# A change to a kernel

A Trainium2 kernel in raw Bass. Each change is traced through the code before it is run; then its result is given, and at the end why.

## The inputs

From the reference program:

~~~python
kernel_name = 'mk_flamingo_gated_d1_seqx_r4_c8a348'
~~~

The reference program's inputs, by name, type and shape:

~~~text
x: float32 [4, 512, 256]
ctx_1024: float32 [4, 512, 256]
g_xattn: float32 [1]
g_ffn: float32 [1]
L0_xattn_wq: float32 [1024, 256]
L0_xattn_wk: float32 [1024, 256]
L0_xattn_wv: float32 [1024, 256]
L0_xattn_wo: float32 [256, 1024]
L0_ffn_shared_up: float32 [2, 128, 256]
L0_ffn_shared_down: float32 [2, 256, 128]
L0_ffn_routed_up: float32 [16, 128, 256]
L0_ffn_routed_down: float32 [16, 256, 128]
L0_ffn_router_w: float32 [16, 256]
~~~

## The kernel

This version passes the check below. Parts that the changes do not touch are left out, as marked.

~~~python
from contextlib import ExitStack
import numpy as np
from concourse import mybir
F32 = mybir.dt.float32
F32R = mybir.dt.float32r
ALU = mybir.AluOpType
ACT = mybir.ActivationFunctionType
AX_X = mybir.AxisListType.X
P = 128
B, L, D = 4, 512, 256
H, DH, W = 16, 64, 64
QUAD = 32
ROPE_BASE = 10000.0
KC = D // P
TT = L // P
G = 4
GD = G * DH
GROUPS = H // G
UNITS = B * GROUPS
CHUNKS = UNITS * G
NS, NR, TOPK = 2, 16, 4
NE = NS + NR
SENT = 8 - TOPK
EPS = 1e-5
SCALE = float(DH) ** -0.5
MASKED = -1e30
PIECE = KC * D
WPIECES = 4 * GROUPS
RAW = 4
WARM_UP = 3
BUFS = 4
ORDER = [("k", 0), ("v", 0), ("q", 0), ("k", 1), ("q", 1), ("v", 1), ("q", 2), ("k", 2), ("v", 2), ("y", 0),
         ("q", 3), ("k", 3), ("v", 3), ("y", 1), ("y", 2), ("y", 3)]
PIECE_OF = {name: i for i, name in enumerate(ORDER)}
LO_ON_V = (0, 1, 2, 4, 6, 7, 8, 10, 12, 14, 16, 18, 20)
OPENED = 5
CLOSING = 61
WEIGHT_STEPS = {5: 9, 6: 10, 7: 11, 8: 12, 9: 13, 11: 14, 13: 15, 41: 16, 45: 17, 49: 18, 51: 19, 53: 20, 55: 21}
PRELOADED = 4
def products(stationary, moving):
    (sh, sl), (mh, ml) = stationary, moving
    return ((sh, mh), (sh, ml), (sl, mh))
def build(nc, x_d, ctx_d, gx_d, gf_d, w_d, e_d, rw_d, cos_d, sin_d, mask_d, ident_d, out_d):
    with ExitStack() as ctx:
        def sb(name, shape, dt=F32):
            return ctx.enter_context(nc.sbuf_tensor(name, shape, dt))
        def sem(name):
            return ctx.enter_context(nc.semaphore(name))
        x = sb("x", [P, B, TT, D])
        wh = sb("wh", [P, NE, PIECE], F32R)
        wl = sb("wl", [P, NE, PIECE], F32R)
        raw = sb("raw", [P, RAW, PIECE])
        xTh = [sb(f"xTh{i}", [P, KC, L], F32R) for i in range(2)]
# ... lines 54 to 104 left out
        gT_d = nc.dram_tensor("gate_scratch", (B, NR, L), F32).ap()
        ring = [ctx.enter_context(nc.psum_tensor(f"ring{i}", [P, 2, L], F32)) for i in range(2)]
        psS = [ctx.enter_context(nc.psum_tensor(f"psS{i}", [P, TT, P], F32)) for i in range(2)]
        psT = ctx.enter_context(nc.psum_tensor("psT", [P, TT, P], F32))
        psO = ctx.enter_context(nc.psum_tensor("psO", [P, L], F32))
# ... lines 110 to 143 left out
        up_pe, f_gelu, f_mul = sem("up_pe"), sem("f_gelu"), sem("f_mul")
        f_hi, f_lo, down_pe = sem("f_hi"), sem("f_lo"), sem("down_pe")
        z_out, out_done = sem("z_out"), sem("out_done")
        def slot(i):
            return i if i < NE else i - NE
        def expert_piece(e):
            return WPIECES + e
# ... lines 151 to 180 left out
        transposed = {2 * p + 3: 2 * p for p in range(CHUNKS // 2)}
        experts = [(b, e) for b in range(B) for e in range(NE)]
        N = len(experts)
        after = {n: [] for n in range(N + 2)}
        for e in range(NS + PRELOADED, NE):
            after[e - PRELOADED].append(("w", expert_piece(e)))
        for b in range(B - 1):
            for e, kind in ((4, "stat"), (6, "norm_a"), (7, "norm_b"), (9, "xT"), (10, "r"), (11, "rexp"),
                            (12, "pick_a"), (13, "pick_b"), (15, "gT")):
                in_part = kind in ("stat", "norm_a", "norm_b", "xT")
                after[b * NE + e].append((kind, b + 1 + (B if in_part else 0)))
            after[b * NE + 15] += [("spread", 4 * (b + 1) + quarter) for quarter in range(4)]
        for b in range(B):
            after[b * NE + NE + 1].append(("z", b))
        in_ring = ("xT", "q", "k", "v", "y", "r", "gT")
        opening = [("k", 0), ("v", 0), ("q", 0), ("k", 1), ("q", 1), ("v", 1), ("q", 2)]
# ... lines 197 to 201 left out
        def banks(job):
            if job in ring_at:
                r = ring[ring_at[job] % 2]
                return [r[:, 0, :], r[:, 1, :]]
            if job == ("gT", 0):
                return [psS[0][:, :, :].rearrange("p t c -> p (t c)")]
            return [psT[:, :, :].rearrange("p t c -> p (t c)"),
                    psO[:, :]]
        def both_banks(job):
            return ring[ring_at[job] % 2]
        def rotated(kind, u, pair=1):
            if kind == "k":
                return 2 * u + pair + 1
            return pair + 1 if u == 0 else u + 2
        def joined(kind, u, pair=1):
            return 2 * u + pair + 1 if kind == "k" or u < 2 else u + 3
        def rotations(kind, u):
            if kind == "k" or u == 0:
                return [(rotated(kind, u, pair), slice(pair, pair + 1)) for pair in range(2)]
            return [(rotated(kind, u), slice(0, 2))]
        def released(job):
            kind, n = job
            return {"xT": (xT_lo, n + 1), "q": (qk_mul[0], rotated("q", n)), "k": (qk_mul[1], rotated("k", n)),
                    "v": (v_out, n + 1), "y": (y_out, n + 1),
                    "r": (r_sub, n + 1), "gT": (gT_out, n + 1)}[kind]
        def fillings(u):
            return u // 2 + 1
        def side(j):
            return 0 if j < B else (j - B) % 2
        def wait_w_lo(eng, i):
            on_v = sum(n <= i for n in LO_ON_V)
            if i in LO_ON_V:
                eng.wait_ge(w_lo_v, on_v)
            else:
                eng.wait_ge(w_lo_p, i + 1 - on_v)
        def wait_slot_free(eng, i):
            if i >= NE:
                kind, g = ORDER[slot(i)]
                eng.wait_ge(y_pe if kind == "y" else v_pe, (B - 1) * GROUPS + g + 1)
        def gated_parts(n):
            if n < NS:
                return xTh[1][:, n, :], xTl[1][:, n, :]
            return oTh[:, n % 2, :], oTl[:, n % 2, :]
        def sums(b, half):
            if b % 2:
                return ring[1][:, half, :]
            return psS[half][:, :, :].rearrange("p t c -> p (t c)")
# ... lines 249 to 251 left out
        def _(sp):
            def load_piece(i):
                if i >= RAW:
                    sp.wait_ge(w_hi, i - RAW + 1)
                    wait_w_lo(sp, i - RAW)
                src = w_d[i] if i < WPIECES else e_d[i - WPIECES]
                sp.dma_start(raw[:, i % RAW, :], src).then_inc(in_raw[i % RAW], 16)
            def load_ctx(b):
                sp.wait_ge(c_lo, b + 1)
                sp.dma_start(craw[:, :, :], ctx_d[b]).then_inc(in_ctx, 16)
            def shift_values(u):
                sp.wait_ge(v_out, u + 1)
                sp.dma_start(v_sh[W:P, u % 2, :, :], v_al[0:W, u % 2, :, :]).then_inc(v_in[u % 2], 16)
                sp.dma_start(v_sh[0:W, u % 2, 1:TT, :],
                             v_al[W:P, u % 2, 0:TT - 1, :]).then_inc(v_in[u % 2], 16)
# ... lines 267 to 299 left out
            def store(b):
                for t in range(TT):
                    sp.wait_ge(z_out, TT * b + t + 1)
                    sp.dma_start(out_d[b][:, t, :], x[:, b, t, :]).then_inc(out_done, 16)
            def do(job):
                kind, n = job
                if kind == "w" and n + RAW < WPIECES + NE:
                    load_piece(n + RAW)
                elif kind == "q" and n % GROUPS == 0 and n // GROUPS + 1 < B:
                    b = n // GROUPS + 1
                    sp.dma_start(x[:, b, :, :], x_d[b]).then_inc(in_x[b], 16)
                    load_ctx(b)
                elif kind == "v":
                    shift_values(n)
                elif kind == "spread":
                    spread_gates(n)
                elif kind == "z":
                    store(n)
            for job in [("w", 0), ("w", 1), ("w", 2), ("w", 3), ("v", 0), ("w", 4), ("w", 5), ("w", 6),
                        ("q", 0), ("v", 1), ("w", 7), ("w", 8)]:
                do(job)
            for c, jobs in steps:
                for job in jobs:
                    do(job)
            for quarter in range(4):
                do(("spread", quarter))
            for n in range(2, N + 2):
                for job in after[n]:
                    do(job)
            sp.wait_ge(out_done, 16 * TT * B)
        @block.gpsimd
        def _(pool):
            links = [0]
            def link(ins):
                links[0] += 1
                ins.then_inc(pool_link, 1)
                pool.wait_ge(pool_link, links[0])
            pool.memset(idle[:, :], 0.0).then_inc(idle_set, 1)
            pool.memset(kT[:, :, :, 0:W], 0.0)
            pool.memset(v_sh[0:W, :, 0, :], 0.0)
            pool.memset(pr[:, :, NR:], -1.0)
            pool.memset(mhalf[:, :], -0.5).then_inc(pool_init, 1)
            pool.wait_ge(pool_init, 1)
            def rotate_q(n):
                part = swap[:, 0, :, :]
                pool.wait_ge(qk_swap[0], rotated("q", n))
                link(pool.tensor_tensor(part, part, sin[:, :].unsqueeze(1).to_broadcast(part.shape),
                                        ALU.mult))
                pool.wait_ge(qk_mul[0], rotated("q", n))
                pool.tensor_tensor(qT[:, n % 2, :, :], qT[:, n % 2, :, :], part,
                                   ALU.add).then_inc(qk_rot[0], 1)
            def rotate_pair(i, n, pair):
                part = swap[:, i, pair, :]
                dst = (qT, kT)[i][:, n % 2, pair, W * i:W * i + L]
                pool.wait_ge(qk_swap[i], rotated("qk"[i], n, pair))
                link(pool.tensor_tensor(part, part, sin[:, :], ALU.mult))
                pool.wait_ge(qk_mul[i], rotated("qk"[i], n, pair))
                pool.tensor_tensor(dst, dst, part, ALU.add).then_inc(qk_rot[i], 1)
            def divide(c):
                pool.wait_ge(s_inv, c + 1)
                pool.tensor_tensor(prob[:, c % BUFS, :, :], prob[:, c % BUFS, :, :],
                                   rinv[:, c % BUFS, :].unsqueeze(2).to_broadcast([P, TT, P]),
                                   ALU.mult).then_inc(s_norm, 1)
            def do(job):
                kind, n = job
                if kind == "w" and n not in LO_ON_V:
                    pool.wait_ge(w_hi, n + 1)
                    pool.tensor_tensor(wl[:, slot(n), :], raw[:, n % RAW, :],
                                       wh[:, slot(n), :].bitcast(F32),
                                       ALU.subtract).then_inc(w_lo_p, 1)
                elif kind == "ctx":
                    pool.wait_ge(c_hi, n + 2)
                    pool.tensor_tensor(xTl[1][:, :, :], craw[:, :, :], xTh[1][:, :, :].bitcast(F32),
                                       ALU.subtract).then_inc(c_lo, 1)
                elif kind == "stat":
                    pool.wait_ge(ln_stat, n + 1)
                    if n:
                        pool.wait_ge(ln_norm, n)
                    power = pool.tensor_tensor(rstd[:, :], vare[:, :], mhalf[:, :], ALU.pow)
                    if n == 0:
                        power.then_inc(ln_rstd, 1)
                        return
                    link(power)
                    pool.tensor_tensor(shift[:, :], nmean[:, :], rstd[:, :], ALU.mult).then_inc(ln_rstd, 1)
            do(("stat", 0))
            pool.wait_ge(ln_norm, 1)
            do(("w", 3))
            pool.wait_ge(in_rope, 32)
            rotate_pair(1, 0, 0)
            rotate_pair(1, 0, 1)
            rotate_pair(0, 0, 0)
            rotate_pair(0, 0, 1)
            do(("w", 5))
            divide(0)
            rotate_pair(1, 1, 0)
            divide(1)
            rotate_pair(0, 1, 0)
            rotate_pair(0, 1, 1)
            divide(2)
            rotate_pair(1, 1, 1)
            divide(3)
            for c, jobs in steps:
                u, k = divmod(c, G)
                if k == 1 and u + 1 < UNITS:
                    rotate_q(u + 1)
                if k == 2 and u + 1 < UNITS:
                    rotate_pair(1, u + 1, 0)
                divide(c - 1)
                if k == 2 and u + 1 < UNITS:
                    rotate_pair(1, u + 1, 1)
                for job in jobs:
                    do(job)
            for c in range(CLOSING - 1, CHUNKS):
                divide(c)
            for n in range(2, N + 2):
                for job in after[n]:
                    do(job)
        @block.scalar
        def _(act):
            def round_bank_pair(dst, job, ready, done):
                act.wait_ge(ready, job[1] + 1)
                two = banks(job)
                if job in ring_at:
                    act.activation(dst[:, :, :], both_banks(job)[:, :, :], ACT.Copy).then_inc(done, 1)
                else:
                    act.activation(dst[:, 0, :], two[0], ACT.Copy)
                    act.activation(dst[:, 1, :], two[1], ACT.Copy).then_inc(done, 1)
            def gelu(n):
                act.wait_ge(up_pe, n + 1)
                if n >= 2:
                    act.wait_ge(f_lo, n - 1)
                act.activation(act_g[:, n % 2, :], ring[0][:, n % 2, :],
                               ACT.Gelu).then_inc(f_gelu, 1)
            def round_gated(n):
                b, e = experts[n]
                if e < NS:
                    act.wait_ge(f_gelu, n + 1)
                else:
                    act.wait_ge(f_mul, b * NR + e - NS + 1)
                if n < NS:
                    act.wait_ge(v_pe, UNITS)
                elif n < NS + 2:
                    act.wait_ge(y_pe, UNITS)
                else:
                    act.wait_ge(down_pe, 2 * (n - 1))
                src = act_g if e < NS else act_f
                act.activation(gated_parts(n)[0], src[:, n % 2, :], ACT.Copy).then_inc(f_hi, 1)
            def expert(n):
                if 1 <= n <= N:
                    round_gated(n - 1)
                if n < N:
                    gelu(n)
            def do(job):
                kind, n = job
                if kind == "w":
                    act.wait_ge(in_raw[n % RAW], 16 * (n // RAW + 1))
                    wait_slot_free(act, n)
                    act.activation(wh[:, slot(n), :], raw[:, n % RAW, :], ACT.Copy).then_inc(w_hi, 1)
                elif kind == "ctx" and n == 0:
                    for kc in range(KC):
                        act.wait_ge(in_ctx0[kc], 16)
                        act.activation(xTh[1][:, kc, :], craw[:, kc, :], ACT.Copy).then_inc(c_hi, 1)
                elif kind == "ctx":
                    act.wait_ge(in_ctx, 16 * n)
                    act.wait_ge(v_pe, GROUPS * n)
                    act.activation(xTh[1][:, :, :], craw[:, :, :], ACT.Copy).then_inc(c_hi, 1)
                elif kind == "xT":
                    round_bank_pair(xTh[side(n)], job, xT_pe, xT_hi)
                elif kind == "v":
                    act.wait_ge(v_pe, n + 1)
                    if n >= 2:
                        act.wait_ge(oT_pe, 2 * (n - 1))
                        act.wait_ge(v_in[n % 2], 32 * (fillings(n) - 1))
                    act.activation(v_al[:, n % 2, :, :].rearrange("p t d -> p (t d)"),
                                   both_banks(job)[:, :, :].rearrange("p a n -> p (a n)"),
                                   ACT.Copy).then_inc(v_out, 1)
                elif kind == "expert":
                    expert(n)
                elif kind == "rexp":
                    act.wait_ge(r_sub, n + 1)
                    act.activation(lexp[:, :, :], lex[:, :, :], ACT.Exp).then_inc(r_exp, 1)
                elif kind in ("norm_a", "norm_b"):
                    normalise(n, kind)
            def normalise(j, kind):
                act.wait_ge(ln_rstd, j + 1)
                act.wait_ge(xT_pe, j)
                for t in range(TT // 2) if kind == "norm_a" else range(TT // 2, TT):
                    last = act.activation(xn[:, t, :], x[:, j % B, t, :], ACT.Identity,
                                          bias=shift[:, t:t + 1], scale=rstd[:, t:t + 1])
                if kind == "norm_b":
                    last.then_inc(ln_norm, 1)
            def softmax_numerator(c):
                act.wait_ge(s_max, c + 1)
                if c >= BUFS:
                    act.wait_ge(p_pe, c - BUFS + 1)
                for t in range(TT):
                    last = act.activation(prob[:, c % BUFS, t, :], sneg[c % BUFS][:, t, :], ACT.Exp,
                                          bias=nmax[:, c % 4, t:t + 1], scale=-1.0,
                                          accum_out=rsum[:, c % 4, t:t + 1])
                last.then_inc(s_exp, 1)
            def copy_transposed(c):
                act.wait_ge(p_pe, c + 1)
                if c >= 4:
                    act.wait_ge(oT_pe, c // 2 - 1)
                act.activation(pT[:, c % 4, :, :], psT[:, :, :], ACT.Copy).then_inc(p_out, 1)
            def round_att(p):
                act.wait_ge(oT_pe, p + 1)
                if p >= 2:
                    act.wait_ge(y_pe, p // 2)
                act.activation(oTh[:, p % 2, :], psO[:, :], ACT.Copy).then_inc(oT_hi, 1)
            for job in (("w", 0), ("ctx", 0), ("w", 1), ("w", 2), ("w", 3), ("xT", 0), ("w", 4), ("w", 5),
                        ("v", 0), ("w", 6)):
                do(job)
            act.wait_ge(in_const, consts)
            act.activation(tg[:, :], gates_in[:, :], ACT.Tanh).then_inc(tg_done, 1)
            act.activation(rw_parts[:, :, 0, :], rw[:, :, :], ACT.Copy).then_inc(rw_hi, 1)
            softmax_numerator(0)
            softmax_numerator(1)
            do(("w", 7))
            do(("v", 1))
            copy_transposed(0)
            copy_transposed(1)
            softmax_numerator(2)
            softmax_numerator(3)
            do(("w", 8))
            round_att(0)
            softmax_numerator(4)
            for c, jobs in steps:
                if c in transposed:
                    copy_transposed(transposed[c])
                if c in attended:
                    round_att(attended[c])
                softmax_numerator(c)
                if c in transposed:
                    copy_transposed(transposed[c] + 1)
                for job in jobs:
                    do(job)
            copy_transposed(58)
            softmax_numerator(61)
            copy_transposed(59)
            do(("rexp", 0))
            round_att(29)
            softmax_numerator(62)
            copy_transposed(60)
            softmax_numerator(63)
            copy_transposed(61)
            expert(0)
            round_att(30)
            copy_transposed(62)
            expert(1)
            copy_transposed(63)
            expert(2)
            for job in after[2]:
                do(job)
            round_att(31)
            expert(3)
            for job in after[3]:
                do(job)
            for n in range(4, N + 2):
                expert(n)
                for job in after[n]:
                    do(job)
        @block.vector
        def _(dve):
            links = [0]
            def link(ins):
                links[0] += 1
                ins.then_inc(dve_link, 1)
                dve.wait_ge(dve_link, links[0])
            def rest_bank_pair(dst, hi, job, hi_done, done):
                dve.wait_ge(hi_done, job[1] + 1)
                two = banks(job)
                if job in ring_at:
                    dve.tensor_tensor(dst[:, :, :], both_banks(job)[:, :, :], hi[:, :, :].bitcast(F32),
                                      ALU.subtract).then_inc(done, 1)
                else:
                    dve.tensor_tensor(dst[:, 0, :], two[0], hi[:, 0, :].bitcast(F32), ALU.subtract)
                    dve.tensor_tensor(dst[:, 1, :], two[1], hi[:, 1, :].bitcast(F32),
                                      ALU.subtract).then_inc(done, 1)
            def statistics(j):
# ... lines 580 to 585 left out
                    if j == 0 and t % 2 == 0:
                        dve.wait_ge(in_x0[t // 2], 16)
                    last = dve.bn_stats(stats[:, t, :], x[:, b, t, :])
                link(last)
                for t in range(TT):
                    last = dve.bn_aggr(mv[:, t, :], stats[:, t, :])
                link(last)
                if j:
                    dve.tensor_scalar(nmean[:, :], mv[:, :, 0], -1.0, None, ALU.mult)
                dve.tensor_scalar(vare[:, :], mv[:, :, 1], EPS, None, ALU.add).then_inc(ln_stat, 1)
            def normalise_first():
                dve.wait_ge(ln_rstd, 1)
                for t in range(TT):
                    last = dve.tensor_scalar(xn[:, t, :], x[:, 0, t, :], mv[:, t, 0:1],
                                             rstd[:, t:t + 1], ALU.subtract, ALU.mult)
                last.then_inc(ln_norm, 1)
            def rotate(job, pair=None):
                kind, u = job
                i = "qk".index(kind)
                if u == 0:
                    dve.wait_ge(in_rope, 32)
                else:
                    dve.wait_ge(qk_rot[i], joined(kind, u - 1))
                if u >= 2:
                    dve.wait_ge(s_pe, G * (u - 1))
                dst = qT[:, u % 2, :, :] if kind == "q" else kT[:, u % 2, :, W:]
                for done, pairs in rotations(kind, u):
                    if pair is not None and pair != pairs.start:
                        continue
                    part = both_banks(job)[:, pairs, :]
                    dve.wait_ge(qk_pe[i], rotated("q", u, pairs.start) if u == 0 else u + 2)
                    dve.stream_shuffle(swap[:, i, pairs, :], part,
                                       [(lane + QUAD // 2) % QUAD for lane in range(QUAD)]
                                       ).then_inc(qk_swap[i], 1)
                    dve.tensor_tensor(dst[:, pairs, :], part,
                                      cos[:, :].unsqueeze(1).to_broadcast(part.shape),
                                      ALU.mult).then_inc(qk_mul[i], 1)
            def router(b):
                job = ("r", b)
                by_parts = banks(job)[0][:, 0:2 * TT * NR].rearrange("p (t a e) -> p t a e", t=TT, a=2)
                dve.wait_ge(r_pe, b + 1)
                link(dve.tensor_copy(lex[:, :, :], by_parts[:, :, 0, :]))
                link(dve.tensor_tensor(lex[:, :, :], lex[:, :, :], by_parts[:, :, 1, :], ALU.add))
                link(dve.tensor_reduce(lmax[:, :], lex[:, :, :], AX_X, ALU.max))
                dve.tensor_tensor(lex[:, :, :], lex[:, :, :],
                                  lmax[:, :].unsqueeze(2).to_broadcast([P, TT, NR]),
                                  ALU.subtract).then_inc(r_sub, 1)
            def pick_a(b):
                dve.wait_ge(r_exp, b + 1)
                link(dve.tensor_reduce(lsum[:, :], lexp[:, :, :], AX_X, ALU.add))
                link(dve.reciprocal(linv[:, :], lsum[:, :]))
                if b == 0:
                    dve.wait_ge(pool_init, 1)
                link(dve.tensor_tensor(pr[:, :, 0:NR], lexp[:, :, :],
                                       linv[:, :].unsqueeze(2).to_broadcast([P, TT, NR]), ALU.mult))
                for t in range(TT):
                    last = dve.max(top[:, t, :], pr[:, t, 0:NR])
                link(last)
            def pick_b(b):
                link(dve.memset(top[:, :, TOPK:8], -1.0))
                for t in range(TT):
                    last = dve.match_replace(rep[:, t, :], top[:, t, :], pr[:, t, :], -2.0)
                link(last)
                if b:
                    dve.wait_ge(gT_pe, b)
                dve.scalar_tensor_tensor(gate[:, :, :], rep[:, :, 0:NR], -1.5, pr[:, :, 0:NR],
                                         ALU.is_lt, ALU.mult).then_inc(r_gate, 1)
            def gated(n):
                b, e = experts[n]
                r = e - NS
                dve.wait_ge(f_gelu, n + 1)
                dve.wait_ge(gate_in[r], 16 * (b + 1))
                if b == 0 and r == 0:
                    dve.wait_ge(p_pe, CHUNKS)
                dve.wait_ge(f_hi, n - 1)
                dve.tensor_tensor(act_f[:, n % 2, :], act_g[:, n % 2, :], gate_bc[:, r, :],
                                  ALU.mult).then_inc(f_mul, 1)
            def rest_gated(n):
                b, e = experts[n]
                dve.wait_ge(f_hi, n + 1)
                hi, lo = gated_parts(n)
                src = act_g if e < NS else act_f
                dve.tensor_tensor(lo, src[:, n % 2, :], hi.bitcast(F32),
                                  ALU.subtract).then_inc(f_lo, 1)
            def expert(n):
                if 1 <= n <= N:
                    rest_gated(n - 1)
                if n < N and experts[n][1] >= NS:
                    gated(n)
            def do(job):
                kind, n = job
                if kind == "w" and n in LO_ON_V:
                    dve.wait_ge(w_hi, n + 1)
                    dve.tensor_tensor(wl[:, slot(n), :], raw[:, n % RAW, :],
                                      wh[:, slot(n), :].bitcast(F32), ALU.subtract
                                      ).then_inc(w_lo_v, 1)
                elif kind == "ctx" and n == 0:
                    for kc in range(KC):
                        dve.wait_ge(c_hi, kc + 1)
                        dve.tensor_tensor(xTl[1][:, kc, :], craw[:, kc, :], xTh[1][:, kc, :].bitcast(F32),
                                          ALU.subtract).then_inc(c_lo, 1)
                elif kind == "stat":
                    statistics(n)
                elif (kind, n) == ("norm", 0):
                    normalise_first()
                elif kind == "xT":
                    rest_bank_pair(xTl[side(n)], xTh[side(n)], job, xT_hi, xT_lo)
                elif kind in "qk":
                    rotate(job)
                elif kind == "y":
                    b = n // GROUPS
                    dve.wait_ge(y_pe, n + 1)
                    if n:
                        dve.wait_ge(y_out, n)
                    else:
                        dve.wait_ge(tg_done, 1)
                    dve.scalar_tensor_tensor(x[:, b, :, :].rearrange("p t d -> p (t d)"),
                                             both_banks(job)[:, :, :].rearrange("p a n -> p (a n)"),
                                             tg[:, 0:1], x[:, b, :, :].rearrange("p t d -> p (t d)"),
                                             ALU.mult, ALU.add).then_inc(y_out, 1)
                elif kind == "r":
                    router(n)
                elif kind == "pick_a":
                    pick_a(n)
                elif kind == "pick_b":
                    pick_b(n)
                elif kind == "gT":
                    dve.wait_ge(gT_pe, n + 1)
                    if n:
                        dve.wait_ge(gT_dram, 16 * n)
                    dve.tensor_copy(gT, banks(job)[0][0:NR, :]).then_inc(gT_out, 1)
                elif kind == "expert":
                    expert(n)
                elif kind == "z":
                    for t in range(TT):
                        dve.wait_ge(down_pe, 2 * NE * (n + 1) - 1 + t // 2)
                        dve.scalar_tensor_tensor(x[:, n, t, :], sums(n, t // 2)[:, t % 2 * D:t % 2 * D + D],
                                                 tg[:, 1:2], x[:, n, t, :],
                                                 ALU.mult, ALU.add).then_inc(z_out, 1)
            def score_max(c):
                dve.wait_ge(s_pe, c + 1)
                if c == 0:
                    dve.wait_ge(in_const, consts)
                if c >= BUFS:
                    dve.wait_ge(s_exp, c - BUFS + 1)
                for t in range(TT):
                    last = dve.tensor_tensor_reduce(sneg[c % BUFS][:, t, :], psS[c % 2][:, t, :],
                                                    mask[:, min(t, 1), :], -SCALE, -MASKED * 1e3,
                                                    ALU.add, ALU.min, nmax[:, c % 4, t:t + 1])
                last.then_inc(s_max, 1)
            def invert(c):
                dve.wait_ge(s_exp, c + 1)
                if c >= BUFS:
                    dve.wait_ge(s_norm, c - BUFS + 1)
                dve.reciprocal(rinv[:, c % BUFS, :], rsum[:, c % BUFS, :]).then_inc(s_inv, 1)
            def rest_att(p):
                dve.wait_ge(oT_hi, p + 1)
                dve.tensor_tensor(oTl[:, p % 2, :], psO[:, :], oTh[:, p % 2, :].bitcast(F32),
                                  ALU.subtract).then_inc(oT_lo, 1)
            for job in (("w", 0), ("ctx", 0), ("stat", 0), ("w", 1), ("w", 2), ("norm", 0)):
                do(job)
            rotate(("k", 0), 0)
            do(("xT", 0))
            rotate(("k", 0), 1)
            do(("w", 4))
            rotate(("q", 0))
            rotate(("k", 1), 0)
            score_max(0)
            score_max(1)
            rotate(("k", 1), 1)
            invert(0)
            rotate(("q", 1))
            invert(1)
            do(("w", 6))
            score_max(2)
            score_max(3)
            invert(2)
            do(("w", 7))
            invert(3)
            rest_att(0)
            score_max(4)
            score_max(5)
            rotate(("q", 2))
            do(("w", 8))
            for c, jobs in steps:
                if c == G + 3:
                    dve.wait_ge(rw_hi, 1)
                    dve.tensor_tensor(rw_parts[:, :, 1, :], rw[:, :, :],
                                      rw_parts[:, :, 0, :].bitcast(F32), ALU.subtract).then_inc(rw_lo, 1)
                if c % 2 == 0:
                    score_max(c)
                    score_max(c + 1)
                invert(c - 1)
                if c in attended:
                    rest_att(attended[c])
                for job in jobs:
                    do(job)
            invert(60)
            router(0)
            score_max(62)
            score_max(63)
            invert(61)
            rest_att(29)
            pick_a(0)
            pick_b(0)
            invert(62)
            invert(63)
            do(("y", UNITS - 2))
            do(("gT", 0))
            rest_att(30)
            expert(1)
            rest_gated(1)
            rest_att(31)
            gated(2)
            for job in after[2]:
                do(job)
            expert(3)
            do(("y", UNITS - 1))
            for job in after[3]:
                do(job)
            for n in range(4, N + 2):
                expert(n)
                for job in after[n]:
                    do(job)
        @block.tensor
        def _(pe):
            def product(out, stationary, moving, start=True, stop=True, check=False):
                n = len(stationary)
                for i, (s, m) in enumerate(zip(stationary, moving)):
                    for j, (a, b) in enumerate(products(s, m)):
                        last = pe.matmul(out, a, b, start=start and i == 0 and j == 0,
                                         stop=stop and i == n - 1 and j == 2,
                                         skip_group_check=check)
                return last
            def weights(i):
                pe.wait_ge(w_hi, i + 1)
                wait_w_lo(pe, i)
            def cols(i, a, n):
                return wh[:, slot(i), a:a + n], wl[:, slot(i), a:a + n]
            def keep_warm(count):
                bank = psS[0][:, :, :].rearrange("p t c -> p (t c)")
                for _ in range(count):
                    pe.matmul(bank, idle[:, 0:P], idle[:, :],
                              start=True, stop=True)
            def claim(job):
                if job == last_y:
                    pe.wait_ge(*released(ring_jobs[-1]))
                elif job in ring_at:
                    at = ring_jobs.index(job)
                    if at >= 2:
                        pe.wait_ge(*released(ring_jobs[at - 2]))
                elif job[0] == "xT" and job[1]:
                    pe.wait_ge(p_out, CHUNKS)
                    pe.wait_ge(oT_lo, CHUNKS // 2)
                    if job[1] > B + 1:
                        pe.wait_ge(gT_out, job[1] - B)
                elif job[0] == "r":
                    pe.wait_ge(xT_lo, B + job[1] + 1)
                elif job == ("gT", 0):
                    pe.wait_ge(s_max, CHUNKS)
                elif job[0] == "gT":
                    pe.wait_ge(r_sub, job[1] + 1)
            def up(n):
                b, e = experts[n]
                i = expert_piece(e)
                if b == 0:
                    weights(i)
                if n < 2:
                    pe.wait_ge(*released(("r", 0)))
                else:
                    pe.wait_ge(f_gelu, n - 1)
                if e == 0:
                    pe.wait_ge(xT_lo, B + b + 1)
                X = side(B + b)
                product(ring[0][:, n % 2, :], [cols(i, kc * P, P) for kc in range(KC)],
                        [(xTh[X][:, kc, :], xTl[X][:, kc, :]) for kc in range(KC)]
                        ).then_inc(up_pe, 1)
            def down(n):
                b, e = experts[n]
                i = expert_piece(e)
                pe.wait_ge(f_lo, n + 1)
                if e == 0:
                    if b >= 2:
                        pe.wait_ge(z_out, TT * (b - 1))
                    elif b:
                        pe.wait_ge(*released(last_y))
                    else:
                        pe.wait_ge(s_max, CHUNKS)
                        pe.wait_ge(gT_out, 1)
                hi, lo = gated_parts(n)
                for t in range(TT):
                    half, at = t // 2, (t % 2) * D
                    last = product(sums(b, half)[:, at:at + D],
                                   [(hi[:, t * P:(t + 1) * P], lo[:, t * P:(t + 1) * P])],
                                   [cols(i, D, D)], start=(e == 0 and t % 2 == 0), stop=(e == NE - 1),
                                   check=True)
                    if t % 2:
                        last.then_inc(down_pe, 1)
            def expert(n):
                if n < N - 1:
                    up(n)
                if n == N - 2:
                    up(n + 1)
                if n >= 4:
                    down(n - 2)
            def do(job):
                kind, n = job
                if kind not in in_ring:
                    return
                claim(job)
                two = banks(job)
                if kind == "xT":
                    if n == 0:
                        pe.wait_ge(in_ident, 16)
                    pe.wait_ge(ln_norm, n + 1)
                    for kc in range(KC):
                        for t in range(TT):
                            last = pe.transpose(two[kc][:, t * P:(t + 1) * P],
                                                xn[:, t, kc * P:(kc + 1) * P], ident[:, :])
                    last.then_inc(xT_pe, 1)
                elif kind in "qk":
                    b, g = divmod(n, GROUPS)
                    i = PIECE_OF[kind, g]
                    weights(i)
                    if kind == "q":
                        pe.wait_ge(xT_lo, b + 1)
                    elif n:
                        pe.wait_ge(c_lo, b + 2)
                    X = 0 if kind == "q" else 1
                    for half in range(2):
                        for kc in range(KC):
                            if (kind, n, half) == ("k", 0, 0):
                                pe.wait_ge(c_lo, kc + 1)
                            last = product(two[half], [cols(i, kc * D + half * P, P)],
                                           [(xTh[X][:, kc, :], xTl[X][:, kc, :])],
                                           start=kc == 0, stop=kc == KC - 1)
                        if n == 0 or half:
                            last.then_inc(qk_pe["qk".index(kind)], 1)
                elif kind == "v":
                    b, g = divmod(n, GROUPS)
                    i = PIECE_OF["v", g]
                    weights(i)
                    pe.wait_ge(c_lo, b + 2)
                    for t in range(TT):
                        last = product(two[t // 2][:, (t % 2) * GD:(t % 2 + 1) * GD],
                                       [(xTh[1][:, kc, t * P:(t + 1) * P],
                                         xTl[1][:, kc, t * P:(t + 1) * P]) for kc in range(KC)],
                                       [cols(i, kc * D, D) for kc in range(KC)])
                    last.then_inc(v_pe, 1)
                elif kind == "y":
                    i = PIECE_OF["y", n % GROUPS]
                    weights(i)
                    pe.wait_ge(oT_lo, 2 * (n + 1))
                    for t in range(TT):
                        last = product(two[t // 2][:, (t % 2) * D:(t % 2 + 1) * D],
                                       [(oTh[:, j, t * P:(t + 1) * P], oTl[:, j, t * P:(t + 1) * P])
                                        for j in range(2)],
                                       [cols(i, j * D, D) for j in range(2)])
                    last.then_inc(y_pe, 1)
                elif kind == "r":
                    pe.wait_ge(rw_lo, 1)
                    pe.wait_ge(xT_lo, B + n + 1)
                    X = side(B + n)
                    for t in range(TT):
                        for kc in range(KC):
                            for part in (xTh[X], xTl[X]):
                                last = pe.matmul(two[0][:, t * 2 * NR:(t + 1) * 2 * NR],
                                                 part[:, kc, t * P:(t + 1) * P],
                                                 rw_parts[:, kc, :, :].rearrange("p a e -> p (a e)"),
                                                 start=kc == 0 and part is xTh[X],
                                                 stop=kc == KC - 1 and part is xTl[X])
                    last.then_inc(r_pe, 1)
                elif kind == "gT":
                    pe.wait_ge(r_gate, n + 1)
                    for t in range(TT):
                        last = pe.transpose(two[0][0:NR, t * P:(t + 1) * P], gate[:, t, :], ident[:, :])
                    last.then_inc(gT_pe, 1)
            def scores(c):
                u, h = divmod(c, G)
                pe.wait_ge(qk_rot[0], joined("q", u, h // 2))
                pe.wait_ge(qk_rot[1], joined("k", u, h // 2))
                if c:
                    pe.wait_ge(s_max, c)
                for blk in range(L // W):
                    t, e = divmod(blk, 2)
                    for odd in range(2):
                        rows = slice(odd * DH, odd * DH + DH)
                        last = pe.matmul(psS[odd][e * W:(e + 1) * W, t, :],
                                         qT[rows, u % 2, h // 2, blk * W:(blk + 1) * W],
                                         kT[rows, u % 2, h // 2, blk * W:(blk + 2) * W],
                                         start=True, stop=True)
                        if blk == L // W - 1:
                            last.then_inc(s_pe, 1)
            def transpose_probs(c):
                pe.wait_ge(s_norm, c + 1)
                if c:
                    pe.wait_ge(p_out, c)
                for t in range(TT):
                    last = pe.transpose(psT[:, t, :], prob[:, c % BUFS, t, :], ident[:, :])
                last.then_inc(p_pe, 1)
            def values(p):
                u, pair = divmod(p, 2)
                pe.wait_ge(p_out, 2 * p + 2)
                if pair == 0:
                    pe.wait_ge(v_out, u + 1)
                    pe.wait_ge(v_in[u % 2], 32 * fillings(u))
                if p:
                    pe.wait_ge(oT_lo, p)
                else:
                    pe.wait_ge(pool_init, 1)
                for blk in range(L // W):
                    t, e = divmod(blk, 2)
                    v = v_al if e else v_sh
                    for h in range(2):
                        head = 2 * pair + h
                        last = pe.matmul(psO[h * DH:(h + 1) * DH, blk * W:(blk + 1) * W],
                                         v[:, u % 2, t, head * DH:(head + 1) * DH],
                                         pT[:, (2 * p + h) % 4, t, e * W:(e + 1) * W],
                                         start=True, stop=True)
                last.then_inc(oT_pe, 1)
            pe.wait_ge(idle_set, 1)
            keep_warm(WARM_UP)
            do(("k", 0))
            do(("v", 0))
            do(("xT", 0))
            keep_warm(1)
            do(("q", 0))
            do(("k", 1))
            scores(0)
            do(("q", 1))
            do(("v", 1))
            transpose_probs(0)
            scores(2)
# ... lines 1019 to 1057 left out
_OUT = ((B, L, D), "float32")
# ... lines 1059 to 1071 left out
def kernel(x, ctx_1024, g_xattn, g_ffn, L0_xattn_wq, L0_xattn_wk, L0_xattn_wv, L0_xattn_wo,
# ... lines 1073 to 1076 left out
    def a(v):
        return np.asarray(v)
# ... lines 1079 to 1086 left out
    w = np.stack([by_kind[kind][g] for kind, g in ORDER])
    up = np.concatenate([a(L0_ffn_shared_up), a(L0_ffn_routed_up)]).reshape(NE, P, KC, P)
    up = up.transpose(0, 3, 2, 1).reshape(NE, P, D)
    down = np.concatenate([a(L0_ffn_shared_down), a(L0_ffn_routed_down)]).transpose(0, 2, 1)
    e = np.concatenate([up, down], 2)
# ... lines 1092 to 1097 left out
    args = [nc.dram_tensor(k, v.shape, F32, kind="ExternalInput").ap() for k, v in arrays.items()]
    args.append(nc.dram_tensor("out", (B, P, TT, D), F32, kind="ExternalOutput").ap())
# ... lines 1100 to 1103 left out
~~~

## The check

Each version is built for the chip and then run in the instruction-level simulator with its race detector on. The run must end, and the outputs must be finite and agree with the reference within bounds. A version can fail by a data race, a semaphore race, a deadlock, NaN or inf, wrong values, a read of memory that it has not written, or a refusal by the build. The simulator fills memory that was never written with NaN and refuses most reads of bytes that still belong to an earlier tile.

## Change 1, to the kernel above

~~~diff
--- before.py
+++ after.py
@@ -441,7 +441,7 @@
                 elif n < NS + 2:
                     act.wait_ge(y_pe, UNITS)
                 else:
-                    act.wait_ge(down_pe, 2 * (n - 1))
+                    act.wait_ge(down_pe, TT * (n - 1))
                 src = act_g if e < NS else act_f
                 act.activation(gated_parts(n)[0], src[:, n % 2, :], ACT.Copy).then_inc(f_hi, 1)
             def expert(n):
@@ -718,7 +718,7 @@
                     expert(n)
                 elif kind == "z":
                     for t in range(TT):
-                        dve.wait_ge(down_pe, 2 * NE * (n + 1) - 1 + t // 2)
+                        dve.wait_ge(down_pe, TT * (NE * (n + 1) - 1) + t + 1)
                         dve.scalar_tensor_tensor(x[:, n, t, :], sums(n, t // 2)[:, t % 2 * D:t % 2 * D + D],
                                                  tg[:, 1:2], x[:, n, t, :],
                                                  ALU.mult, ALU.add).then_inc(z_out, 1)
@@ -879,8 +879,7 @@
                                    [(hi[:, t * P:(t + 1) * P], lo[:, t * P:(t + 1) * P])],
                                    [cols(i, D, D)], start=(e == 0 and t % 2 == 0), stop=(e == NE - 1),
                                    check=True)
-                    if t % 2:
-                        last.then_inc(down_pe, 1)
+                    last.then_inc(down_pe, 1)
             def expert(n):
                 if n < N - 1:
                     up(n)
~~~

### Trace

1. The hunks, in order.
 - `round_gated` (scalar): the threshold on `down_pe` goes from `2 * (n - 1)` to `TT * (n - 1)`. It guards `oTh`/`oTl`, or `xTh[1]`/`xTl[1]` for n < 2.
 - `z` job (vector): the threshold goes from `2 * NE * (n + 1) - 1 + t // 2` to `TT * (NE * (n + 1) - 1) + t + 1`. It guards reads of `sums(n, t // 2)`.
 - `down` (tensor): `down_pe` is incremented after every t, not only odd t. The semaphore now rises by 4 per expert, to 288 over 72 experts.

2. Scalar wait: does the new count still mean that the reader of the old slot has finished?
 - `gated_parts(n)` reuses slot n % 2, last read by `down(n - 2)`. Downs 0..n-2 make n - 1 experts.
 - For n = 4 the wait is 12, which is downs 0, 1 and 2 complete. For n = 37 it is 144, downs 0..35. For n = 71 it is 280, downs 0..69.
 - Each matches 4 per expert, and the Trainium skill states that matmuls complete in program order, so the count names those downs. This wait closes.

3. Other users of `down_pe`: the printed users are these two waits and the one increment. No printed wait keeps the old scale. The left-out PE tail orders the last `down` calls and is not guessed at. Every increment comes from one in-order engine, so no two sources can satisfy a wait between them.

4. `z` thresholds by hand, NE = 18.
 - n = 0: old values were 35, 35, 36, 36; new values are 69, 70, 71, 72. Expert 17 raises the count from 68 to 72, one per t.
 - n = 1: 141..144. n = 3: 285..288, the last four increments.
 - So the read of quarter t now needs quarter t of the last expert and nothing after it. For those exact bytes, the value is final.

5. Banks behind `sums`.
 - For even b, `psS[half]` is [P, 4, 128] fp32, which is 2048 bytes per partition: one whole bank. For odd b, `ring[1][:, half, :]` is 512 fp32, also one bank.
 - `down` writes `sums(b, half)[:, at:at + D]` with `half, at = t // 2, (t % 2) * D`. Thus t = 0 and t = 1 share one bank, columns 0..255 and 256..511, and t = 2 and t = 3 share the other.
 - The removed `if t % 2:` published the count only when a bank was finished, and the old `t // 2` threshold made the vector engine wait for that.

6. Question: can the vector engine read quarter 0 while the tensor engine writes quarter 1?
 - At 69 the vector engine starts `scalar_tensor_tensor` on `psS[0]` columns 0..255, all 128 partitions.
 - The tensor engine's next instructions are the three matmuls of t = 1 into `psS[0]` columns 256..511. Between them and the increment for t = 0 there is no wait: `down` waits only at its head, on `f_lo` and, for e == 0, on earlier releases.
 - No semaphore orders those writes against the read; `z_out` is next consulted by `down` for the first expert of a later batch.
 - The Trainium skill's PSUM page says that a tensor-engine write and a vector-engine access to the same bank and quadrant at once raise a collision, even at disjoint columns. Distinct columns therefore do not close it.

7. Does the timing in practice keep them apart?
 - For n = 3, `down(71)` needs `f_lo` at 72, produced by `rest_gated(71)` in vector iteration 72. By program order the vector engine then goes on towards `z` 3 at iteration N + 1 = 73, with no further expert job there because `1 <= n <= N` and `n < N` both fail.
 - It reaches the wait for 285 with nothing else to do and reads as soon as t = 0 lands, while t = 1 streams. The overlap is direct.
 - For n = 0, `z` sits in iteration 19 behind `rest_gated(18)`, so the overlap depends on timing, but the accesses remain unordered.

8. Remaining pairs.
 - At t = 1 the next PE writes are t = 2, in the other bank; no conflict there.
 - At t = 2 the vector engine reads `sums(n, 1)` columns 0..255 while t = 3 writes columns 256..511 of the same bank: the same fault again.
 - After t = 3 the next batch's downs use the other pair of banks, and `z_out` guards the return at b >= 2.

9. Would something else strike earlier? The count never falls short, so no hang follows, and operands and shapes are unchanged. A value error, if any, would come only from the collision itself. The finer split gives unordered PE writes and vector reads in one PSUM bank at each `z` job for t = 0 and t = 2, first at batch 0. The forecast is a PSUM bank conflict reported as a data race.

Verdict before the run: it fails with a data race (chance of passing: 6 in 100).

### Result

The version failed with a data race.

~~~text
PsumBankConflict: PSUM bank conflict (core 0): DVE READ(psS0) and the earlier PE WRITE(psS0) both use PSUM bank 4, partitions 0-31, and nothing orders them: the earlier instruction is PE instruction #2854 and engine DVE is only synchronized with PE instructions through #2851.
Prior Instruction I-7329 :  PE Matmult out=[dt.float32@psS0_set+256:[[512, 128], [1, 256]]] in=[dt.float32r@wh_set+7936:[[9216, 128], [1, 256]], dt.float32r@oTl_set+640:[[1024, 128], [1, 128]]] start_tensor_calc=False stop_tensor_calc=True tile_size=(128, 128) tile_position=(0, 0)  update:S[down_pe]++1
Current Instruction I-3374 : DVE TensorScalarPtr wait:S[down_pe]>=69 out=[dt.float32@x_set:[[4096, 128], [1, 256]]] in=[dt.float32@psS0_set:[[512, 128], [1, 256]], dt.float32@tg_set+1:[[2, 128], [1, 1]], dt.float32@x_set:[[4096, 128], [1, 256]]] op0=AluOpType.mult reverse0=False op1=AluOpType.add reverse1=False apply_transpose=False is_tensor_scalar_addr=False is_scalar_tensor_tensor=True is_tensor_tensor_scan=False negate_second_output=False  update:S[z_out]++1
~~~

## Why change 1 failed

Another version passed the same check. Against the failing version:

~~~diff
--- before.py
+++ after.py
@@ -718,7 +718,7 @@
                     expert(n)
                 elif kind == "z":
                     for t in range(TT):
-                        dve.wait_ge(down_pe, TT * (NE * (n + 1) - 1) + t + 1)
+                        dve.wait_ge(down_pe, TT * (NE * (n + 1) - 1) + t // 2 * 2 + 2)
                         dve.scalar_tensor_tensor(x[:, n, t, :], sums(n, t // 2)[:, t % 2 * D:t % 2 * D + D],
                                                  tg[:, 1:2], x[:, n, t, :],
                                                  ALU.mult, ALU.add).then_inc(z_out, 1)
~~~

The `z` job waits for `TT * (NE * (n + 1) - 1) + t + 1`. For n = 0 and t = 0 that is 69, the first of the four increments by batch 0's last expert. It shows that quarter 0 is done and nothing later.

For b = 0, `sums` maps quarters 0 and 1 to the same tensor, `psS[0]`, which is 512 fp32 per partition and so one 2 KiB bank. After the increment for t = 0, the tensor engine goes straight on to three matmuls into columns 256 to 511. The vector engine's read of columns 0 to 255 needs only 69. The message agrees: DVE is ordered through PE #2851 and the conflicting write, I-7329, is #2854, three matmuls later, at offset 256 of psS0.

The deciding rule is the PSUM page's: a tensor-engine write and a vector access to one bank and quadrant must be ordered, even at disjoint columns. The message names both: PSUM bank 4, partitions 0-31.

The passing kernel incremented only under `if t % 2:`, so its thresholds 35 and 36 each meant a finished bank. The repair's `t // 2 * 2 + 2` gives 70, 70, 72, 72, so each read waits for its bank's last matmul: a cure.

A chip would be harmed if the accesses overlap: the page measures `PSUM_COLLISION` and wrong read data. This kernel on a chip: not run.

The trace in hindsight. Step 6 decided it: two quarters share a bank, and no wait separates the t = 1 matmuls from the read released at 69. Its count of three matmuls fits #2851 against #2854.

Step 1 is false where it says the scalar wait guards "`xTh[1]`/`xTl[1]` for n < 2": those trips wait on `v_pe`, and the `down_pe` branch runs only from n = 4, on `oTh`/`oTl`. The finding does not depend on it.

The thresholds 12, 144, 280, 69 to 72, 141 to 144 and 285 to 288 recount correctly. Step 3 left the unprinted PE tail open. The result settles step 7's doubt about batch 0: the checker objects to missing order there. The second pair in step 8, t = 2 against t = 3, is gone in the passing version, whose read of t = 2 waits for 72.

To carry over. When a change makes a semaphore count finer than a PSUM bank, check that each vector read still waits for the last tensor-engine write into its bank and quadrant, as well as for the columns it reads.
